# A change to a kernel

A Trainium2 kernel in raw Bass for eight cores. Each change is traced through the code before it is run; then its result is given, and at the end why.

## The inputs

From the reference program:

~~~python
kernel_name = 'mk_recurrent_d1_jaxref_2048_d39b8a'
def setup_inputs(seed: int = 0):
    np.random.seed(seed)
    _w = jnp.asarray
    def _L0_attn_setup():
        import jax, jax.numpy as jnp
        import numpy as np
        B, L, C, K = (4, 1024, 32, 64)
        key = jax.random.key(seed)
        k1, k2, k3, k4, k5 = jax.random.split(key, 5)
        scale = 1.0 / np.sqrt(K)
        return {'x': jax.random.normal(k1, (B, L, C * K), dtype=jnp.float32), 'Wqkv': jax.random.normal(k2, (C, K, 3 * K), dtype=jnp.float32) * scale, 'bqkv': jax.random.normal(k3, (C, 3 * K), dtype=jnp.float32) * 0.02, 'Wout': jax.random.normal(k4, (K, K), dtype=jnp.float32) * scale, 'bout': jax.random.normal(k5, (K,), dtype=jnp.float32) * 0.02}
    _L0_attn_in = _L0_attn_setup()
    def _L0_ffn_setup():
        import jax, jax.numpy as jnp
        import numpy as np
        HIDDEN = 2048
        INTER = 8192
        B, S = (4, 1024)
        def _qmatmul(x, w_int8, scale):
            y = jnp.einsum('bsh,ho->bso', x, w_int8.astype(x.dtype))
            return y * scale
        key = jax.random.key(seed)
        ks = jax.random.split(key, 7)
        x = jax.random.normal(ks[0], (B, S, HIDDEN), dtype=jnp.float32)
        w_gate = jax.random.randint(ks[1], (HIDDEN, INTER), -128, 128, dtype=jnp.int32).astype(jnp.int8)
        w_up = jax.random.randint(ks[2], (HIDDEN, INTER), -128, 128, dtype=jnp.int32).astype(jnp.int8)
        w_down = jax.random.randint(ks[3], (INTER, HIDDEN), -128, 128, dtype=jnp.int32).astype(jnp.int8)
        s_gate = jax.random.uniform(ks[4], (INTER,), dtype=jnp.float32) * 0.02 + 0.001
        s_up = jax.random.uniform(ks[5], (INTER,), dtype=jnp.float32) * 0.02 + 0.001
        s_down = jax.random.uniform(ks[6], (HIDDEN,), dtype=jnp.float32) * 0.02 + 0.001
        return {'x': x, 'w_gate': w_gate, 'w_up': w_up, 'w_down': w_down, 's_gate': s_gate, 's_up': s_up, 's_down': s_down}
    _L0_ffn_in = _L0_ffn_setup()
    _d = {
        "L0_attn_x": _L0_attn_in["x"],
        "L0_attn_Wqkv": _L0_attn_in["Wqkv"],
        "L0_attn_bqkv": _L0_attn_in["bqkv"],
        "L0_attn_Wout": _L0_attn_in["Wout"],
        "L0_attn_bout": _L0_attn_in["bout"],
        "L0_ffn_w_gate": _L0_ffn_in["w_gate"],
        "L0_ffn_w_up": _L0_ffn_in["w_up"],
        "L0_ffn_w_down": _L0_ffn_in["w_down"],
        "L0_ffn_s_gate": _L0_ffn_in["s_gate"],
        "L0_ffn_s_up": _L0_ffn_in["s_up"],
        "L0_ffn_s_down": _L0_ffn_in["s_down"],
    }
    _x0 = _d["L0_attn_x"]
    _d["L0_attn_x"] = jax.random.normal(jax.random.fold_in(jax.random.key(seed), 1), (4, 4096, 2048), dtype=_x0.dtype)
    del _x0
    return _d
~~~

## The kernel

This version passes the check below. Parts that the changes do not touch are left out, as marked.

~~~python
import numpy as np
import concourse.bass as bass
import concourse.mybir as mybir
from concourse.bass_utils import run_bass_kernel_spmd
from contextlib import ExitStack
F32 = mybir.dt.float32
BF16 = mybir.dt.bfloat16
I8 = mybir.dt.int8
AF = mybir.ActivationFunctionType
ALU = mybir.AluOpType
N_CORES = 8
D = 2048
CH = 16
NE = 32
M = 64
J = 16
NTOK = 2048
TT = 512
NTT = NTOK // TT
NS = NTOK // 64
NG = NS * 8
NU = M * NTT
NB = NTT * 4 * 4 * 4
EPS = 1e-5
def host_pack(inputs):
# ... lines 26 to 59 left out
    sd_col = np.ascontiguousarray(sd.reshape(J, 128).T)
    return x, dict(wqkv_pk=wqkv_pk, bqkv_col=bqkv_col, wout_pk=wout_pk, bout_col=bout_col,
                   wgu_pk=wgu_pk, wd_pk=wd_pk, sg_col=sg_col, su_col=su_col, sd_col=sd_col)
MF = 12
UNITS = ([(m, tt, tt * MF + m) for tt in range(NTT) for m in range(MF)]
         + [(m, tt, 3 * MF + m) for m in range(MF, M - 2) for tt in range(NTT)]
         + [(m, tt, 3 * MF + m) for tt in range(NTT) for m in (M - 2, M - 1)])
LOADS = {ld: m for m, tt, ld in UNITS}
NLD = len(LOADS)
LAST_OF_LD = {ld: u for u, (m, tt, ld) in enumerate(UNITS)}
U0 = 4
NSLOT = NU + NB // 2
SLOW = 12
RATE = 1.399
Q_SLOT = 28
def by_dve(x):
    return x % 8 in (1, 3, 4, 5, 7)
def dve_chunks(x):
    return len([1 for i in range(x) if by_dve(i)])
def ln_slot(ti):
    return 2 + 2 * (ti - 4)
def slot_of(t):
    return U0 + 2 * t if t < SLOW else U0 + 2 * SLOW + int((t - SLOW) * RATE)
GROUPS_AT = [[] for _ in range(NSLOT + 1)]
for _t in range(NG + 5):
    GROUPS_AT[slot_of(_t)].append(_t)
def build_program():
    nc = bass.Bass("TRN2", target_bir_lowering=False)
    x_tm = nc.dram_tensor("x_tm", [NTOK, D], F32, kind="ExternalInput").ap()
    x_fm = nc.dram_tensor("x_fm", [D, NTOK], F32, kind="ExternalInput").ap()
    wqkv_in = nc.dram_tensor("wqkv_pk", [128, 48 * 128], F32, kind="ExternalInput").ap()
    bqkv_in = nc.dram_tensor("bqkv_col", [128, 48], F32, kind="ExternalInput").ap()
    wout_in = nc.dram_tensor("wout_pk", [128, 64], F32, kind="ExternalInput").ap()
    bout_in = nc.dram_tensor("bout_col", [128, 1], F32, kind="ExternalInput").ap()
    wgu_in = nc.dram_tensor("wgu_pk", [M, 128, 2 * CH * 128], I8, kind="ExternalInput").ap()
    wd_in = nc.dram_tensor("wd_pk", [J, 128, M * 128], I8, kind="ExternalInput").ap()
    sg_in = nc.dram_tensor("sg_col", [128, M], F32, kind="ExternalInput").ap()
    su_in = nc.dram_tensor("su_col", [128, M], F32, kind="ExternalInput").ap()
    sd_in = nc.dram_tensor("sd_col", [128, J], F32, kind="ExternalInput").ap()
    y_fm = nc.dram_tensor("y_fm", [D, NTOK], F32, kind="ExternalOutput").ap()
    fuse_d = nc.dram_tensor("fuse_d", [NTT, 128, M * TT], BF16, kind="Internal").ap()
    qkv_d = nc.dram_tensor("qkv_d", [NS, 128, 64 * 64], BF16, kind="Internal").ap()
    s_d = nc.dram_tensor("s_d", [NS, 128, J * 64], BF16, kind="Internal").ap()
    with ExitStack() as ctx:
        def sb(name, shape, dt):
            return ctx.enter_context(nc.sbuf_tensor(name, shape, dt))
        def sem(name):
            return ctx.enter_context(nc.semaphore(name))
        xn = sb("xn", [128, CH * NTOK], BF16)
        wring = sb("wring", [128, 2 * 4096], BF16)
        E_b = sb("E_b", [128, 6 * 4096], BF16)
        zl1 = sb("zl1", [128, 2048], BF16)
# ... lines 112 to 116 left out
        sig = sb("sig", [128, 3 * TT], BF16)
        gs = sb("gs", [128, 4 * TT], BF16)
        us = sb("us", [128, 3 * TT], BF16)
        wqkv_b = sb("wqkv_b", [128, 48 * 128], BF16)
        wout_b = sb("wout_b", [128, 64], BF16)
        ident = sb("ident", [128, 128], BF16)
        s_stage = sb("s_stage", [128, 2 * J * 64], BF16)
        fin = sb("fin", [128, 4096], F32)
        xnb1 = sb("xnb1", [128, D], BF16)
        lnz = sb("lnz", [128, 2 * 128], F32)
        rz = sb("rz", [128, 2 * 128], BF16)
# ... lines 128 to 139 left out
        lnv = sb("lnv", [128, 2], F32)
        rstd = sb("rstd", [128, 2], F32)
        nb = sb("nb", [128, 2], F32)
        pb = [ctx.enter_context(nc.psum_tensor(f"pb{i}", [128, 512], F32)) for i in range(8)]
        e_f32 = E_b[:].bitcast(F32)
        fin_bf = fin[:].bitcast(BF16)
        xt = ([e_f32[:, i * 2048:(i + 1) * 2048] for i in range(4)]
              + [fin[:, (i % 2) * 2048:(i % 2 + 1) * 2048] for i in range(12)])
        xnb = [qkv[:, i * 2048:(i + 1) * 2048] for i in range(4)] + [xnb1[:, :]] * 12
        def stage(f):
            if f < 12:
                return E_b[:, f * 2048:(f + 1) * 2048]
            return fin_bf[:, (f % 4) * 2048:(f % 4 + 1) * 2048]
        xfin = [fin[:, i * 512:(i + 1) * 512] for i in range(4)]
        sfin = [fin_bf[:, 4096 + i * 2048:4096 + (i + 1) * 2048] for i in range(2)]
        d_small = sem("d_small")
        d_wqkv = [sem(f"d_wqkv{i}") for i in range(3)]
        d_wout = sem("d_wout")
        d_x = [sem(f"d_x{i}") for i in range(6)]
        d_w = [sem(f"d_w{i}") for i in range(2)]
        d_wd = [sem(f"d_wd{i}") for i in range(4)]
        d_fst = [sem(f"d_fst{i}") for i in range(4)]
        d_sp0 = sem("d_spf")
        d_sp = [sem(f"d_sp{i}") for i in range(4)]
        d_acc = [sem(f"d_acc{i}") for i in range(6)]
        d_sub = [sem(f"d_sub{i}") for i in range(2)]
        d_s = [sem(f"d_s{i}") for i in range(2)]
        d_fq = [sem(f"d_fq{i}") for i in range(4)]
        d_sfin = [sem(f"d_sfin{i}") for i in range(2)]
        d_xfin = [sem(f"d_xfin{i}") for i in range(4)]
        d_y = [sem(f"d_y{i}") for i in range(4)]
        g_ident = sem("g_ident")
        a_ln = sem("a_ln")
        a_xt = sem("a_xt")
        a_q = sem("a_q")
        a_ffn = sem("a_ffn")
        a_exp = sem("a_exp")
        a_rz = sem("a_rz")
        a_s = sem("a_s")
        a_dn = sem("a_dn")
        v_const = sem("v_const")
        v_bn = sem("v_bn")
        v_xt = sem("v_xt")
        v_q = sem("v_q")
        v_max = sem("v_max")
        v_S = sem("v_S")
        v_msub = sem("v_msub")
        v_l1 = sem("v_l1")
        v_l2 = sem("v_l2")
        v_l3 = sem("v_l3")
        v_u = sem("v_u")
        v_uE = sem("v_uE")
        v_fuse = sem("v_fuse")
        v_fa = sem("v_fa")
        v_fin = sem("v_fin")
        p_t = sem("p_t")
        p_q = sem("p_q")
        p_ffn = sem("p_ffn")
        p_z = sem("p_z")
        p_ctx = sem("p_ctx")
        p_wd = sem("p_wd")
        def j_of(n):
            return n % 16
        def x_sem(ti):
            return d_x[ti] if ti < 4 else d_x[4 + ti % 2]
        def spills_before(f):
            return 16 * (6 * (f // 12 - 1) + (0, 4, 5)[f % 12 // 4])
        def x_count(ti):
            return 16 if ti < 4 else 16 * ((ti - 4) // 2 + 1)
        def t_bank(ti, f):
            return pb[(4 * ti + f) % 8] if ti < 4 else pb[7]
        def t_fill(u):
            return [(ti, f) for ti in range(4, 16) for f in range(4) if ln_slot(ti) + 2 + f // 2 == u]
        def gs_out(n):
            if n < 48:
                return gs[:, (n % 3) * TT:(n % 3 + 1) * TT]
            return wqkv_b[:, (n % 12) * TT:(n % 12 + 1) * TT]
        def sync_engine(e):
            for dst, src in ((bias_c, bqkv_in), (bout_c, bout_in), (sg_c, sg_in), (su_c, su_in), (sd_c, sd_in)):
                e.dma_start(out=dst[:], in_=src).then_inc(d_small, 16)
            def spill(sp):
                tt, f = sp // 12, sp % 12
                done = d_sp0 if tt == 0 else d_sp[sp % 4]
                e.wait_ge(a_q, 4 * (sp + 1) - dve_chunks(min(4 * (sp + 1), 48)))
                if tt == 0:
                    e.wait_ge(v_q, dve_chunks(4 * (sp + 1)))
                dst = qkv_d[tt * 8:(tt + 1) * 8].rearrange("s p f -> p s f")
                src = stage(sp).rearrange("p (s f) -> p s f", s=8)
                if f < 4:
                    for h in (0, 1):
                        for r in (0, 1):
                            o = (16 * h + 4 * f) * 64
                            e.dma_start(out=dst[64 * r:64 * r + 64, :, o:o + 256],
                                        in_=src[64 * h:64 * h + 64]).then_inc(done, 16)
                else:
                    o = (f + 4) * 256
                    e.dma_start(out=dst[:, :, o:o + 256], in_=src).then_inc(done, 16)
            def load_sub(s):
                tt = s // 8
                if s >= 2:
                    e.wait_ge(v_u, 8 * (s - 1))
                if tt == 0:
                    e.wait_ge(d_sp0, 16 * 24)
                else:
                    for i in range(4):
                        e.wait_ge(d_sp[i], 16 * 6 * tt)
                e.dma_start(out=qkv[:, (s % 2) * 4096:(s % 2 + 1) * 4096], in_=qkv_d[s]).then_inc(d_sub[s % 2], 16)
            def store_fuse(u):
                m, tt = UNITS[u][:2]
                e.wait_ge(v_fuse, 2 * (u + 1))
                e.dma_start(out=fuse_d[tt, :, m * TT:(m + 1) * TT],
                            in_=gs[:, (u % 4) * TT:(u % 4 + 1) * TT]).then_inc(d_fst[u % 4], 16)
            def store_s(s):
                e.wait_ge(a_s, 2 * (s + 1))
                e.dma_start(out=s_d[s], in_=s_stage[:, (s % 2) * 1024:(s % 2 + 1) * 1024]).then_inc(d_s[s % 2], 16)
            def load_fuse(tt, q):
                if tt == 0:
                    last = max(u for u, (m, t, ld) in enumerate(UNITS) if t == 0 and m // 16 == q)
                    for i in range(4):
                        n = len([u for u in range(last + 1) if u % 4 == i])
                        e.wait_ge(d_fst[i], 16 * n)
                    e.wait_ge(p_ffn, NU - 8 + 2 * (q + 1))
                else:
                    if q == 0 and tt == 1:
                        for i in range(4):
                            e.wait_ge(d_fst[i], 16 * len([u for u in range(NU) if u % 4 == i]))
                    e.wait_ge(p_wd, ((tt - 1) * 4 + 3) * 16 + q * 4 + 4)
                e.dma_start(out=xn[:, q * 8192:(q + 1) * 8192],
                            in_=fuse_d[tt, :, q * 8192:(q + 1) * 8192]).then_inc(d_fq[q], 16)
            def load_sfin(gr):
                tt, jg = gr // 4, gr % 4
                if gr >= 2:
                    e.wait_ge(v_fin, 8 * (gr - 1))
                e.wait_ge(d_s[0], 16 * 4 * (tt + 1))
                e.wait_ge(d_s[1], 16 * 4 * (tt + 1))
                e.dma_start(
                    out=sfin[gr % 2].rearrange("p (s f) -> p s f", s=8),
                    in_=s_d[tt * 8:(tt + 1) * 8, :, jg * 256:(jg + 1) * 256].rearrange("s p f -> p s f"),
                ).then_inc(d_sfin[gr % 2], 16)
            def load_xfin(n):
                tt, j = n // J, j_of(n)
                if n >= 4:
                    e.wait_ge(d_y[n % 4], 16 * (n // 4))
                e.dma_start(out=xfin[n % 4],
                            in_=x_fm[j * 128:(j + 1) * 128, tt * TT:(tt + 1) * TT]).then_inc(d_xfin[n % 4], 16)
            def store_y(n):
                tt, j = n // J, j_of(n)
                e.wait_ge(v_fin, 2 * (n + 1))
                e.dma_start(out=y_fm[j * 128:(j + 1) * 128, tt * TT:(tt + 1) * TT],
                            in_=xfin[n % 4]).then_inc(d_y[n % 4], 16)
            for u in range(NSLOT + 4):
                if u < 3:
                    for sp in range(4 * u, 4 * u + 4):
                        spill(sp)
                if u == 3:
                    load_sub(0)
                    load_sub(1)
                if 2 <= u < NU + 2:
                    store_fuse(u - 2)
                X = 48 + u - 1 - Q_SLOT
                if 48 <= X < 192 and X % 4 == 3:
                    spill(X // 4)
                for s in range(2, NS):
                    if slot_of(8 * (s - 1) + 3) + 1 == u:
                        load_sub(s)
                for s in range(NS):
                    if slot_of(8 * s + 12) + 1 == u:
                        store_s(s)
                for q in range(4):
                    if u == NU - 8 + 2 * q + 2:
                        load_fuse(0, q)
                if u >= NU:
                    b0 = 2 * (u - NU)
                    tt, jg, q = b0 // 64, b0 // 16 % 4, b0 // 4 % 4
                    if jg == 3 and b0 % 4 == 2 and tt < 3:
                        load_fuse(tt + 1, q)
                    gr = b0 // 16
                    if b0 % 16 == 0 and gr < 12:
                        load_sfin(gr)
                    if b0 == 8:
                        for n in range(4):
                            load_xfin(n)
                    if b0 % 16 in (0, 2, 4, 6) and 1 <= gr <= 12:
                        n = 4 * (gr - 1) + b0 % 16 // 2
                        store_y(n)
                        load_xfin(n + 4)
            load_sfin(12)
            load_sfin(13)
            for gr in range(12, 16):
                for n in range(4 * gr, 4 * gr + 4):
                    store_y(n)
                    if n + 4 < 64:
                        load_xfin(n + 4)
                if gr + 2 < 16:
                    load_sfin(gr + 2)
            for i in range(4):
                e.wait_ge(d_y[i], 16 * 16)
        def scalar_engine(e):
            def norm(ti):
                b = ti % 2
                e.activation(lnv[:, b:b + 1], mv[:, 2 * b + 1:2 * b + 2], AF.Ln,
                             bias=eps_c[:, :])._wait_ge(v_bn, 6 * (ti + 1)).then_inc(a_ln, 1)
                e.activation(rstd[:, b:b + 1], lnv[:, b:b + 1], AF.Exp,
                             scale=-0.5)._wait_ge(a_ln, 4 * ti + 1).then_inc(a_ln, 1)
                e.activation(nb[:, b:b + 1], nmean[:, b:b + 1], AF.Identity,
                             scale=rstd[:, b:b + 1])._wait_ge(a_ln, 4 * ti + 2).then_inc(a_ln, 1)
                if ti >= 5:
                    e.wait_ge(p_t, 4 * ti)
                e.activation(xnb[ti], xt[ti], AF.Identity, bias=nb[:, b:b + 1],
                             scale=rstd[:, b:b + 1])._wait_ge(a_ln, 4 * ti + 3).then_inc(a_ln, 1)
            def evict_t(ti, f):
                o = ti // 4 * 8192 + f * 4 * TT
                dst = xn[:, o:o + 4 * TT].rearrange("p (c n) -> p c n", c=4)
                e.activation(dst[:, :, (ti % 4) * 128:(ti % 4 + 1) * 128],
                             t_bank(ti, f)[:, 0:512].rearrange("p (c n) -> p c n", c=4),
                             AF.Copy)._wait_ge(p_t, 4 * ti + f + 1).then_inc(a_xt, 1)
            def evict_q(X):
                x, f = X % 48, X // 4
                if x % 4 == 0 and f >= 16:
                    e.wait_ge(d_sp[f % 4], spills_before(f))
                bank = pb[4 + X % 4] if X < 48 else pb[7]
                dst = stage(f).rearrange("p (s c n) -> p s c n", s=8, c=4)[:, :, x % 4, :]
                e.activation(dst, bank[:, 0:512].rearrange("p (s n) -> p s n", s=8), AF.Identity,
                             bias=bias_c[:, x:x + 1],
                             scale=0.125 if 16 <= x < 32 else 1.0)._wait_ge(p_q, X + 1).then_inc(a_q, 1)
            def evict_unit(u):
                m, b, g, r = UNITS[u][0], u % 2, u % 4, u % 3
                e_b = e32[:, b * TT:(b + 1) * TT]
                gate, up = pb[2 * b][:, 0:TT], pb[2 * b + 1][:, 0:TT]
                e.wait_ge(p_ffn, u + 1)
                o = e.activation(e_b, gate, AF.Relu, bias=lim_c[:, :], scale=sg_c[:, m:m + 1])
                if u >= 2:
                    o._wait_ge(a_ffn, 6 * (u - 1))
                o.then_inc(a_ffn, 1)
                o = e.activation(gs[:, g * TT:(g + 1) * TT], gate, AF.Identity, scale=sg_c[:, m:m + 1])
                if u >= 4:
                    o._wait_ge(d_fst[g], 16 * (u // 4))
                o.then_inc(a_ffn, 1)
                e.activation(e_b, e_b, AF.Exp, bias=lim_c[:, :],
                             scale=-1.0)._wait_ge(a_ffn, 6 * u + 1).then_inc(a_ffn, 1)
                o = e.activation(us[:, r * TT:(r + 1) * TT], up, AF.Identity, scale=su_c[:, m:m + 1])
                if u >= 3:
                    o._wait_ge(v_fuse, 2 * (u - 2))
                o.then_inc(a_ffn, 1)
                e.activation(e_b, e_b, AF.Ln, bias=ones_c[:, :])._wait_ge(a_ffn, 6 * u + 3).then_inc(a_ffn, 1)
                e.activation(sig[:, r * TT:(r + 1) * TT], e_b, AF.Exp,
                             scale=-1.0)._wait_ge(a_ffn, 6 * u + 5).then_inc(a_ffn, 1)
            def evict_down(n):
                j, b = j_of(n), n % 2
                e_b = e32[:, b * TT:(b + 1) * TT]
                bank = pb[n % 4][:, 0:TT]
                e.wait_ge(p_wd, (n // 4) * 16 + 13 + n % 4)
                if n >= 2:
                    e.wait_ge(v_fa, n - 1)
                if n < 3:
                    e.wait_ge(v_fuse, 2 * NU)
                    e.wait_ge(d_fst[n], 16 * len([u for u in range(NU) if u % 4 == n]))
                elif n < 48:
                    e.wait_ge(v_fin, 2 * (n - 2))
                elif n < 60:
                    e.wait_ge(p_q, 192)
                else:
                    e.wait_ge(v_fin, 2 * (n - 11))
                o = e.activation(e_b, bank, AF.Relu, bias=lim_c[:, :], scale=sd_c[:, j:j + 1])
                if n >= 2:
                    o._wait_ge(a_dn, 5 * (n - 1))
                o.then_inc(a_dn, 1)
                e.activation(gs_out(n), bank, AF.Identity, scale=sd_c[:, j:j + 1]).then_inc(a_dn, 1)
                e.activation(e_b, e_b, AF.Exp, bias=lim_c[:, :],
                             scale=-1.0)._wait_ge(a_dn, 5 * n + 1).then_inc(a_dn, 1)
                e.activation(e_b, e_b, AF.Ln, bias=ones_c[:, :])._wait_ge(a_dn, 5 * n + 3).then_inc(a_dn, 1)
                e.activation(sig[:, b * TT:(b + 1) * TT], e_b, AF.Exp,
                             scale=-1.0)._wait_ge(a_dn, 5 * n + 4).then_inc(a_dn, 1)
            def recip(t):
                z = (t % 2) * 128
                e.activation(lnz[:, z:z + 128], pb[6][:, z:z + 128], AF.Ln)._wait_ge(p_z, t + 1).then_inc(a_rz, 1)
                if t >= 2:
                    e.wait_ge(v_u, t - 1)
                e.activation(rz[:, z:z + 128], lnz[:, z:z + 128], AF.Exp,
                             scale=-1.0)._wait_ge(a_rz, 2 * t + 1).then_inc(a_rz, 1)
            def exp_group(t):
                ev = E_b[:, (t % 6) * 4096:(t % 6 + 1) * 4096]
                e.activation(ev, ev, AF.Exp)._wait_ge(v_msub, t + 1).then_inc(a_exp, 1)
            def evict_s(s):
                if s >= 2:
                    e.wait_ge(d_s[s % 2], 16 * (s // 2))
                for h in (0, 1):
                    o = (s % 2) * 1024 + h * 512
                    e.activation(s_stage[:, o:o + 512], pb[4 + h][:, 0:512], AF.Identity,
                                 bias=bout_c[:, :])._wait_ge(p_ctx, 8 * (s + 1)).then_inc(a_s, 1)
            e.wait_ge(v_const, 3)
            norm(0)
# ... lines 432 to 438 left out
            for u in range(NSLOT + 1):
                X = 48 + u - 1 - Q_SLOT
                if 48 <= X < 192:
                    evict_q(X)
                if 1 <= u <= NU:
                    evict_unit(u - 1)
                if u < 3:
# ... lines 446 to 451 left out
                for ti in range(4, 16):
                    if ln_slot(ti) + 1 == u:
                        norm(ti)
                if u > NU:
                    for b in (2 * (u - 1 - NU), 2 * (u - 1 - NU) + 1):
                        if b // 4 % 4 == 3:
                            evict_down(b // 16 * 4 + b % 4)
                for t in GROUPS_AT[u]:
                    if 0 <= t - 2 < NG:
                        recip(t - 2)
                    if t < NG:
                        exp_group(t)
                    if t >= 5 and (t - 5) % 8 == 7:
# ... lines 465 to 468 left out
        def vector_engine(e):
# ... lines 470 to 472 left out
            def stats(ti):
                b = ti % 2
                e.wait_ge(x_sem(ti), x_count(ti))
                if ti >= 2:
                    e.wait_ge(a_ln, 4 * (ti - 1))
                for c in range(4):
                    e.bn_stats(bst[:, b * 24 + c * 6:b * 24 + c * 6 + 6],
                               xt[ti][:, c * 512:(c + 1) * 512]).then_inc(v_bn, 1)
                e.bn_aggr(mv[:, 2 * b:2 * b + 2],
                          bst[:, b * 24:(b + 1) * 24])._wait_ge(v_bn, 6 * ti + 4).then_inc(v_bn, 1)
                e.tensor_scalar_mul(nmean[:, b:b + 1], mv[:, 2 * b:2 * b + 1],
                                    -1.0)._wait_ge(v_bn, 6 * ti + 5).then_inc(v_bn, 1)
            def evict_t(ti, f):
                o = ti // 4 * 8192 + f * 4 * TT
                dst = xn[:, o:o + 4 * TT].rearrange("p (c n) -> p c n", c=4)
                e.tensor_copy(dst[:, :, (ti % 4) * 128:(ti % 4 + 1) * 128],
                              t_bank(ti, f)[:, 0:512].rearrange("p (c n) -> p c n", c=4),
                              )._wait_ge(p_t, 4 * ti + f + 1).then_inc(v_xt, 1)
            def evict_q(x):
                f = x // 4
                dst = stage(f).rearrange("p (s c n) -> p s c n", s=8, c=4)[:, :, x % 4, :]
                src = pb[4 + x % 4][:, 0:512].rearrange("p (s n) -> p s n", s=8)
                if 16 <= x < 32:
                    o = e.tensor_scalar(dst, src, 0.125, bias_c[:, x:x + 1], ALU.mult, ALU.add)
                else:
                    o = e.tensor_scalar(dst, src, bias_c[:, x:x + 1], None, ALU.add)
                o._wait_ge(p_q, x + 1).then_inc(v_q, 1)
            def fuse_gate(u):
                b, g = u % 3, u % 4
                g_v = gs[:, g * TT:(g + 1) * TT]
                e.tensor_tensor(g_v, g_v, sig[:, b * TT:(b + 1) * TT],
                                ALU.mult)._wait_ge(a_ffn, 6 * (u + 1)).then_inc(v_fuse, 1)
            def fuse_up(u):
                b, g = u % 3, u % 4
                g_v = gs[:, g * TT:(g + 1) * TT]
                e.tensor_tensor(g_v, g_v, us[:, b * TT:(b + 1) * TT],
                                ALU.mult)._wait_ge(v_fuse, 2 * u + 1).then_inc(v_fuse, 1)
            def gate_out(n):
                b = n % 2
                e.tensor_tensor(gs_out(n), gs_out(n), sig[:, b * TT:(b + 1) * TT],
                                ALU.mult)._wait_ge(a_dn, 5 * (n + 1)).then_inc(v_fa, 1)
            def final(n):
                gr = n // 4
                s_v = sfin[gr % 2].rearrange("p (s j n) -> p s j n", s=8, j=4)[:, :, n % 4, :]
                e.wait_ge(d_sfin[gr % 2], 16 * (gr // 2 + 1))
                g_3 = gs_out(n).rearrange("p (s n) -> p s n", s=8)
                e.tensor_tensor(g_3, g_3, s_v, ALU.mult)._wait_ge(v_fa, n + 1).then_inc(v_fin, 1)
                e.wait_ge(d_xfin[n % 4], 16 * (n // 4 + 1))
                e.tensor_tensor(xfin[n % 4], gs_out(n), xfin[n % 4],
                                ALU.add)._wait_ge(v_fin, 2 * n + 1).then_inc(v_fin, 1)
            def maxima(s):
                o = (s % 2) * 4096
                w = 13 * s
                k3 = qkv[:, o:o + 2048]
                e.wait_ge(d_sub[s % 2], 16 * (s // 2 + 1))
                if s:
                    e.wait_ge(v_l2, 8 * s - 1)
                    e.wait_ge(v_msub, 8 * s)
                hi, lo = zl1[:, 0:1024], zl1[:, 1024:2048]
                e.tensor_tensor(hi, k3[:, 0:1024], k3[:, 1024:2048], ALU.max).then_inc(v_max, 1)
                e.tensor_tensor(lo, k3[:, 0:1024], k3[:, 1024:2048], ALU.min).then_inc(v_max, 1)
                for i, n in enumerate((512, 256, 128, 64)):
                    e.tensor_tensor(hi[:, 0:n], hi[:, 0:n], hi[:, n:2 * n],
                                    ALU.max)._wait_ge(v_max, w + 2 * i + 1).then_inc(v_max, 1)
                    e.tensor_tensor(lo[:, 0:n], lo[:, 0:n], lo[:, n:2 * n],
                                    ALU.min)._wait_ge(v_max, w + 2 * i + 2).then_inc(v_max, 1)
                q3 = qkv[:, o + 2048:o + 3072].rearrange("p (i n) -> p i n", i=CH)
                hb = hi[:, 0:64].unsqueeze(1).broadcast_to([128, CH, 64])
                lb = lo[:, 0:64].unsqueeze(1).broadcast_to([128, CH, 64])
                m3 = smax[:, :].rearrange("p (i n) -> p i n", i=CH)
                t3 = zl2[:, 0:1024].rearrange("p (i n) -> p i n", i=CH)
                if s:
                    e.wait_ge(v_l3, 8 * s - 1)
                e.tensor_tensor(m3, q3, hb, ALU.mult)._wait_ge(v_max, w + 9).then_inc(v_max, 1)
                e.tensor_tensor(t3, q3, lb, ALU.mult)._wait_ge(v_max, w + 10).then_inc(v_max, 1)
                e.tensor_tensor(m3, m3, t3, ALU.max)._wait_ge(v_max, w + 12).then_inc(v_max, 1)
            def scores(t):
                s, i = t // 8, t % 8
                o = (s % 2) * 4096
                ev = E_b[:, (t % 6) * 4096:(t % 6 + 1) * 4096].rearrange("p (i e n) -> p i e n", i=2, e=NE)
                q4 = qkv[:, o + 2048 + i * 128:o + 2048 + (i + 1) * 128].rearrange(
                    "p (i n) -> p i n", i=2).unsqueeze(2).broadcast_to([128, 2, NE, 64])
                k4 = qkv[:, o:o + 2048].rearrange("p (e n) -> p e n", e=NE).unsqueeze(1).broadcast_to(
                    [128, 2, NE, 64])
                if t >= 6:
                    e.wait_ge(p_ctx, t - 5)
                e.tensor_tensor(ev, q4, k4, ALU.mult).then_inc(v_S, 1)
            def subtract(t):
                s, i = t // 8, t % 8
                ev = E_b[:, (t % 6) * 4096:(t % 6 + 1) * 4096].rearrange("p (i e n) -> p i e n", i=2, e=NE)
                m4 = smax[:, i * 128:(i + 1) * 128].rearrange(
                    "p (i n) -> p i n", i=2).unsqueeze(2).broadcast_to([128, 2, NE, 64])
                if i == 0:
                    e.wait_ge(v_max, 13 * (s + 1))
                e.tensor_tensor(ev, ev, m4, ALU.subtract)._wait_ge(v_S, t + 1).then_inc(v_msub, 1)
            def halve1(t):
                ev = E_b[:, (t % 6) * 4096:(t % 6 + 1) * 4096].rearrange("p (i f) -> p i f", i=2)
                l1 = zl1[:, :].rearrange("p (i f) -> p i f", i=2)
                if t:
                    e.wait_ge(v_l2, t)
                if t % 8 == 7 and t + 1 < NG:
                    e.wait_ge(v_max, 13 * ((t + 1) // 8 + 1))
                e.tensor_tensor(l1, ev[:, :, 0:1024], ev[:, :, 1024:2048],
                                ALU.add)._wait_ge(a_exp, t + 1).then_inc(v_l1, 1)
            def halve2(t):
                l1 = zl1[:, :].rearrange("p (i f) -> p i f", i=2)
                l2 = zl2[:, :].rearrange("p (i f) -> p i f", i=2)
                if t:
                    e.wait_ge(v_l3, t)
                e.tensor_tensor(l2, l1[:, :, 0:512], l1[:, :, 512:1024],
                                ALU.add)._wait_ge(v_l1, t + 1).then_inc(v_l2, 1)
            def halve3(t):
                l2 = zl2[:, :].rearrange("p (i f) -> p i f", i=2)
                l3 = zl3[:, (t % 2) * 512:(t % 2 + 1) * 512].rearrange("p (i f) -> p i f", i=2)
                if t >= 2:
                    e.wait_ge(p_z, t - 1)
                e.tensor_tensor(l3, l2[:, :, 0:256], l2[:, :, 256:512],
                                ALU.add)._wait_ge(v_l2, t + 1).then_inc(v_l3, 1)
            def weight(t):
                s, i = t // 8, t % 8
                o = (s % 2) * 4096 + 3072 + i * 128
                if t:
                    e.wait_ge(v_uE, t)
                e.tensor_tensor(u_b[:, :], qkv[:, o:o + 128], rz[:, (t % 2) * 128:(t % 2 + 1) * 128],
                                ALU.mult)._wait_ge(a_rz, 2 * (t + 1)).then_inc(v_u, 1)
            def weigh(t):
                ev = E_b[:, (t % 6) * 4096:(t % 6 + 1) * 4096].rearrange("p (i e n) -> p i e n", i=2, e=NE)
                u4 = u_b[:, :].rearrange("p (i n) -> p i n", i=2).unsqueeze(2).broadcast_to([128, 2, NE, 64])
                e.tensor_tensor(ev, ev, u4, ALU.mult)._wait_ge(v_u, t + 1).then_inc(v_uE, 1)
# ... lines 602 to 623 left out
            n_fa = 0
            for t in range(NG + 3):
                if t % 8 == 0 and t < NG:
                    maxima(t // 8)
                fused = []
                while n_fuse < NU and n_fuse <= slot_of(t) - 2:
                    fused.append(n_fuse)
                    n_fuse += 1
                if t < NG:
                    scores(t)
                for u in fused[:1]:
                    fuse_gate(u)
                if t < NG:
                    subtract(t)
                for u in fused[:1]:
                    fuse_up(u)
                for u in range(slot_of(t - 1) + 1 if t else U0, slot_of(t) + 1):
                    for ti in range(4, 16):
                        if ln_slot(ti) == u:
                            stats(ti)
                while n_fa < 60 and NU + (n_fa // 4 * 16 + 12 + n_fa % 4) // 2 + 1 <= slot_of(t):
                    gate_out(n_fa)
                    if n_fa < 48:
                        final(n_fa)
                    n_fa += 1
                if 0 <= t - 1 < NG:
                    halve1(t - 1)
                for u in fused[1:]:
                    fuse_gate(u)
                if t >= 3:
                    weight(t - 3)
                if 0 <= t - 1 < NG:
                    halve2(t - 1)
                for u in fused[1:]:
                    fuse_up(u)
                if 0 <= t - 1 < NG:
                    halve3(t - 1)
                if t >= 3:
# ... lines 662 to 668 left out
        def tensor_engine(e):
            def transpose(ti, f):
                if f == 0:
                    e.wait_ge(a_ln, 4 * (ti + 1))
                if ti >= 4:
                    e.wait_ge(a_xt, 8 + 4 * (ti - 4) + f)
                    e.wait_ge(a_q, 48 - dve_chunks(48))
                    e.wait_ge(v_q, dve_chunks(48))
                elif ti >= 2:
                    e.wait_ge((a_xt, v_xt)[f % 2], 2 * (ti - 2) + f // 2 + 1)
                for li in range(4):
                    c = 4 * f + li
                    o = e.matmul(t_bank(ti, f)[:, li * 128:(li + 1) * 128], xnb[ti][:, c * 128:(c + 1) * 128],
                                 ident[:, :], start=True, stop=True)
                o.then_inc(p_t, 1)
            def qkv_chunk(X):
                tt, x = X // 48, X % 48
                if X < 48:
                    bank = pb[4 + x % 4]
                    if x >= 4 and by_dve(x - 4):
                        e.wait_ge(v_q, dve_chunks(x - 3))
                    elif x >= 4:
                        e.wait_ge(a_q, x - 3 - dve_chunks(x - 3))
                else:
                    bank = pb[7]
                    e.wait_ge(a_q, X - dve_chunks(48))
                    e.wait_ge(a_xt, 56)
                c = x % 16
                if X in (16, 32):
                    e.wait_ge(d_wqkv[X // 16], 16)
                e.matmul(bank[:, 0:512], wqkv_b[:, x * 128:(x + 1) * 128],
                         xn[:, tt * 8192 + c * TT:tt * 8192 + (c + 1) * TT],
                         start=True, stop=True).then_inc(p_q, 1)
            def gate_up(u, c):
                m, tt, ld = UNITS[u]
                w = (ld % 2) * 4096
                rv = xn[:, tt * 8192 + c * TT:tt * 8192 + (c + 1) * TT]
                e.matmul(pb[2 * (u % 2)][:, 0:TT], wring[:, w + c * 128:w + (c + 1) * 128], rv,
                         start=(c == 0), stop=(c == CH - 1))
                o = e.matmul(pb[2 * (u % 2) + 1][:, 0:TT], wring[:, w + (CH + c) * 128:w + (CH + c + 1) * 128], rv,
                             start=(c == 0), stop=(c == CH - 1))
                if c == CH - 1:
                    o.then_inc(p_ffn, 1)
            def unit_start(u):
                m, tt, ld = UNITS[u]
                e.wait_ge(d_w[ld % 2], 16 * (ld // 2 + 1))
                if u % MF == 0 and u < NTT * MF:
                    e.wait_ge(a_xt, 8 + 16 * tt)
                    e.wait_ge(v_xt, 8)
                if u >= 2:
                    e.wait_ge(a_ffn, 6 * (u - 2) + 4)
            def down_block(b):
                tt, jg, q, jj = b // 64, b // 16 % 4, b // 4 % 4, b % 4
                n = b // 16 * 4 + jj
                if b % 4 == 0 and jg == 0:
                    e.wait_ge(d_fq[q], 16 * (tt + 1))
                if q == 0:
                    if n < 4:
                        e.wait_ge(a_ffn, 6 * NU)
                    else:
                        e.wait_ge(a_dn, 5 * (n - 4) + 2)
                e.wait_ge(d_wd[b % 4], 16 * (b // 4 + 1))
                for mi in range(16):
                    o = e.matmul(pb[jj][:, 0:TT], wring[:, (b % 4) * 2048 + mi * 128:(b % 4) * 2048 + (mi + 1) * 128],
                                 xn[:, q * 8192 + mi * TT:q * 8192 + (mi + 1) * TT],
                                 start=(q == 0 and mi == 0), stop=(q == 3 and mi == 15))
                o.then_inc(p_wd, 1)
            def sums(t):
                e.wait_ge(v_l3, t + 1)
                if t:
                    e.wait_ge(a_rz, 2 * t - 1)
                l3 = zl3[:, (t % 2) * 512:(t % 2 + 1) * 512].rearrange("p (i e n) -> p i e n", i=2, e=4)
                for k in range(4):
                    o = e.matmul(pb[6][:, (t % 2) * 128:(t % 2 + 1) * 128], ident[:, :], l3[:, :, k, :],
                                 start=(k == 0), stop=(k == 3))
                o.then_inc(p_z, 1)
            def project(t):
                s, i = t // 8, t % 8
                e.wait_ge(d_acc[t % 6], 16 * (t // 6 + 1))
                if i == 0 and s:
                    e.wait_ge(a_s, 2 * s)
                c4 = E_b[:, (t % 6) * 4096:(t % 6) * 4096 + 2048].rearrange("p (h j n) -> p h j n", j=16, h=2)
                for g in (0, 1):
                    for h in (0, 1):
                        o = e.matmul(pb[4 + g][64 * h:64 * h + 64, 0:512], wout_b[:, :],
                                     c4[:, h, 8 * g:8 * g + 8, :], start=(i == 0), stop=(i == 7),
                                     tile_position=(0, 64 * h))
                o.then_inc(p_ctx, 1)
            e.wait_ge(g_ident, 2)
            for ti in range(4):
                for f in range(4):
                    transpose(ti, f)
            for u in range(NSLOT):
                if u < NU:
                    unit_start(u)
                    if u == 0:
                        e.wait_ge(d_wqkv[0], 16)
                        e.wait_ge(d_wout, 16)
                    for c in range(CH):
# ... lines 768 to 774 left out
                        if c == 7:
                            for t in GROUPS_AT[u]:
                                if 0 <= t - 5 < NG:
                                    project(t - 5)
                                if 0 <= t - 2 < NG:
                                    sums(t - 2)
                    if 48 <= 48 + u - Q_SLOT < 192:
                        qkv_chunk(48 + u - Q_SLOT)
                else:
                    down_block(2 * (u - NU))
                    for t in GROUPS_AT[u]:
                        if 0 <= t - 5 < NG:
                            project(t - 5)
                        if 0 <= t - 2 < NG:
                            sums(t - 2)
                    down_block(2 * (u - NU) + 1)
        def gpsimd_engine(e):
            def load_x(ti):
                e.dma_start(out=xt[ti], in_=x_tm[ti * 128:(ti + 1) * 128, :]).then_inc(x_sem(ti), 16)
            def load_w(ld):
                if ld >= 2:
                    e.wait_ge(p_ffn, LAST_OF_LD[ld - 2] + 1)
                e.dma_start(out=wring[:, (ld % 2) * 4096:(ld % 2 + 1) * 4096],
                            in_=wgu_in[LOADS[ld]]).then_inc(d_w[ld % 2], 16)
            for ti in range(4):
                load_x(ti)
            e.memset(ident[:, :], 0.0).then_inc(g_ident, 1)
            e.affine_select(ident[:, :], ident[:, :], pattern=[[-1, 128]], compare_op=ALU.not_equal, fill=1.0,
                            base=0, channel_multiplier=1)._wait_ge(g_ident, 1).then_inc(g_ident, 1)
            load_w(0)
            e.dma_start(out=wqkv_b[:, 0:2048], in_=wqkv_in[:, 0:2048]).then_inc(d_wqkv[0], 16)
            e.dma_start(out=wout_b[:, :], in_=wout_in).then_inc(d_wout, 16)
            load_w(1)
            for i in (1, 2):
                e.dma_start(out=wqkv_b[:, i * 2048:(i + 1) * 2048],
                            in_=wqkv_in[:, i * 2048:(i + 1) * 2048]).then_inc(d_wqkv[i], 16)
            load_x(4)
            load_x(5)
            def load_wd(b):
                jg, q, jj = b // 16 % 4, b // 4 % 4, b % 4
                if b < 4:
                    e.wait_ge(p_ffn, LAST_OF_LD[NLD - 2 + b // 2] + 1)
                else:
                    e.wait_ge(p_wd, b - 3)
                e.dma_start(out=wring[:, (b % 4) * 2048:(b % 4 + 1) * 2048],
                            in_=wd_in[jg * 4 + jj][:, q * 2048:(q + 1) * 2048]).then_inc(d_wd[b % 4], 16)
            def add_pair(t):
                b = (t % 6) * 4096
                e.wait_ge(v_uE, t + 1)
                e.dma_start(out=E_b[:, b:b + 2048], in_=E_b[:, b + 2048:b + 4096],
                            accum_op=ALU.add).then_inc(d_acc[t % 6], 16)
            for u in range(1, NSLOT):
                for ld in range(2, NLD):
                    if LAST_OF_LD[ld - 2] + 1 == u:
                        load_w(ld)
                for ti in range(6, 16):
                    if ln_slot(ti - 2) + 2 == u:
                        e.wait_ge(a_ln, 4 * (ti - 1))
                        load_x(ti)
                first = 2 * (u - NU) + 3
                if u == NU:
                    for b in range(3):
                        load_wd(b)
                if u >= NU and first < NB:
                    load_wd(first)
                for t in GROUPS_AT[u - 1]:
                    if 0 <= t - 3 < NG:
                        add_pair(t - 3)
                if u >= NU and first + 1 < NB:
                    load_wd(first + 1)
        block = ctx.enter_context(nc.Block())
        @block.sync
        def _(e):
            sync_engine(e)
        @block.vector
        def _(e):
            vector_engine(e)
        @block.scalar
        def _(e):
            scalar_engine(e)
        @block.tensor
        def _(e):
            tensor_engine(e)
        @block.gpsimd
        def _(e):
            gpsimd_engine(e)
    return nc
def kernel(**inputs):
    x, shared = host_pack(inputs)
    nc = build_program()
    in_maps = []
    for i in range(N_CORES):
        xc = x[i * NTOK:(i + 1) * NTOK]
        m = dict(x_tm=np.ascontiguousarray(xc), x_fm=np.ascontiguousarray(xc.T))
        m.update(shared)
        in_maps.append(m)
    res = run_bass_kernel_spmd(nc, in_maps, core_ids=list(range(N_CORES)))
    outs = [np.ascontiguousarray(np.asarray(res.results[i]["y_fm"]).T) for i in range(N_CORES)]
    return np.concatenate(outs, axis=0).reshape(4, 4096, D).astype(np.float32)
~~~

## The check

Each version is built for the chip and then run in the instruction-level simulator with its race detector on. The run must end, and the outputs must be finite and agree with the reference within bounds. A version can fail by a data race, a semaphore race, a deadlock, NaN or inf, wrong values, a read of memory that it has not written, or a refusal by the build. The simulator fills memory that was never written with NaN and refuses most reads of bytes that still belong to an earlier tile. The race detector takes semaphore waits and drains, with what follows from them, as order. Queue order serves between TensorE's matmuls and transposes, except in the row-tile case below; on another engine it does not order a compute instruction's write after an earlier compute instruction's read, whatever the distance. It also counts as data races, when nothing orders them, two engines on one PSUM bank and 32-partition quadrant, reads included; two matmuls from different row tiles of one tiling mode into one bank and quadrant; and two Pool instructions in which different Q7 cores both read or both write the same 16 partitions, the cores being counted from each operand's start partition. A wait on an engine's compute instruction covers its earlier compute instructions. Most reads of SBUF or PSUM bytes last written under another tensor's name are refused, padding included.

## Change 1, to the kernel above

~~~diff
--- before.py
+++ after.py
@@ -157,7 +157,7 @@
         d_wout = sem("d_wout")
         d_x = [sem(f"d_x{i}") for i in range(6)]
         d_w = [sem(f"d_w{i}") for i in range(2)]
-        d_wd = [sem(f"d_wd{i}") for i in range(4)]
+        d_wd = [sem(f"d_wd{i}") for i in range(5)]
         d_fst = [sem(f"d_fst{i}") for i in range(4)]
         d_sp0 = sem("d_spf")
         d_sp = [sem(f"d_sp{i}") for i in range(4)]
@@ -198,6 +198,10 @@
         p_z = sem("p_z")
         p_ctx = sem("p_ctx")
         p_wd = sem("p_wd")
+        def wd_room(b):
+            if b % 5 == 4:
+                return xnb1
+            return wring[:, (b % 5) * 2048:(b % 5 + 1) * 2048]
         def j_of(n):
             return n % 16
         def x_sem(ti):
@@ -213,7 +217,13 @@
         def gs_out(n):
             if n < 48:
                 return gs[:, (n % 3) * TT:(n % 3 + 1) * TT]
-            return wqkv_b[:, (n % 12) * TT:(n % 12 + 1) * TT]
+            if n < 60:
+                return wqkv_b[:, (n % 12) * TT:(n % 12 + 1) * TT]
+            return gs[:, (n % 4) * TT:(n % 4 + 1) * TT]
+        def x_out(n):
+            if n < 48:
+                return xfin[n % 4]
+            return e_f32[:, (n % 16) * TT:(n % 16 + 1) * TT]
         def sync_engine(e):
             for dst, src in ((bias_c, bqkv_in), (bout_c, bout_in), (sg_c, sg_in), (su_c, su_in), (sd_c, sd_in)):
                 e.dma_start(out=dst[:], in_=src).then_inc(d_small, 16)
@@ -278,15 +288,17 @@
                 ).then_inc(d_sfin[gr % 2], 16)
             def load_xfin(n):
                 tt, j = n // J, j_of(n)
-                if n >= 4:
+                if n == 48:
+                    e.wait_ge(p_ctx, NG)
+                elif 4 <= n < 48:
                     e.wait_ge(d_y[n % 4], 16 * (n // 4))
-                e.dma_start(out=xfin[n % 4],
+                e.dma_start(out=x_out(n),
                             in_=x_fm[j * 128:(j + 1) * 128, tt * TT:(tt + 1) * TT]).then_inc(d_xfin[n % 4], 16)
             def store_y(n):
                 tt, j = n // J, j_of(n)
                 e.wait_ge(v_fin, 2 * (n + 1))
                 e.dma_start(out=y_fm[j * 128:(j + 1) * 128, tt * TT:(tt + 1) * TT],
-                            in_=xfin[n % 4]).then_inc(d_y[n % 4], 16)
+                            in_=x_out(n)).then_inc(d_y[n % 4], 16)
             for u in range(NSLOT + 4):
                 if u < 3:
                     for sp in range(4 * u, 4 * u + 4):
@@ -322,14 +334,15 @@
                     if b0 % 16 in (0, 2, 4, 6) and 1 <= gr <= 12:
                         n = 4 * (gr - 1) + b0 % 16 // 2
                         store_y(n)
-                        load_xfin(n + 4)
+                        if n < 44:
+                            load_xfin(n + 4)
             load_sfin(12)
+            for n in range(48, 64):
+                load_xfin(n)
             load_sfin(13)
             for gr in range(12, 16):
                 for n in range(4 * gr, 4 * gr + 4):
                     store_y(n)
-                    if n + 4 < 64:
-                        load_xfin(n + 4)
                 if gr + 2 < 16:
                     load_sfin(gr + 2)
             for i in range(4):
@@ -396,10 +409,10 @@
                     e.wait_ge(d_fst[n], 16 * len([u for u in range(NU) if u % 4 == n]))
                 elif n < 48:
                     e.wait_ge(v_fin, 2 * (n - 2))
-                elif n < 60:
+                elif n == 48:
                     e.wait_ge(p_q, 192)
-                else:
-                    e.wait_ge(v_fin, 2 * (n - 11))
+                elif n == 60:
+                    e.wait_ge(v_fin, 2 * 48)
                 o = e.activation(e_b, bank, AF.Relu, bias=lim_c[:, :], scale=sd_c[:, j:j + 1])
                 if n >= 2:
                     o._wait_ge(a_dn, 5 * (n - 1))
@@ -518,7 +531,7 @@
                 g_3 = gs_out(n).rearrange("p (s n) -> p s n", s=8)
                 e.tensor_tensor(g_3, g_3, s_v, ALU.mult)._wait_ge(v_fa, n + 1).then_inc(v_fin, 1)
                 e.wait_ge(d_xfin[n % 4], 16 * (n // 4 + 1))
-                e.tensor_tensor(xfin[n % 4], gs_out(n), xfin[n % 4],
+                e.tensor_tensor(x_out(n), gs_out(n), x_out(n),
                                 ALU.add)._wait_ge(v_fin, 2 * n + 1).then_inc(v_fin, 1)
             def maxima(s):
                 o = (s % 2) * 4096
@@ -727,9 +740,10 @@
                         e.wait_ge(a_ffn, 6 * NU)
                     else:
                         e.wait_ge(a_dn, 5 * (n - 4) + 2)
-                e.wait_ge(d_wd[b % 4], 16 * (b // 4 + 1))
+                e.wait_ge(d_wd[b % 5], 16 * (b // 5 + 1))
+                room = wd_room(b)
                 for mi in range(16):
-                    o = e.matmul(pb[jj][:, 0:TT], wring[:, (b % 4) * 2048 + mi * 128:(b % 4) * 2048 + (mi + 1) * 128],
+                    o = e.matmul(pb[jj][:, 0:TT], room[:, mi * 128:(mi + 1) * 128],
                                  xn[:, q * 8192 + mi * TT:q * 8192 + (mi + 1) * TT],
                                  start=(q == 0 and mi == 0), stop=(q == 3 and mi == 15))
                 o.then_inc(p_wd, 1)
@@ -814,10 +828,12 @@
                 jg, q, jj = b // 16 % 4, b // 4 % 4, b % 4
                 if b < 4:
                     e.wait_ge(p_ffn, LAST_OF_LD[NLD - 2 + b // 2] + 1)
+                elif b == 4:
+                    e.wait_ge(p_t, 64)
                 else:
-                    e.wait_ge(p_wd, b - 3)
-                e.dma_start(out=wring[:, (b % 4) * 2048:(b % 4 + 1) * 2048],
-                            in_=wd_in[jg * 4 + jj][:, q * 2048:(q + 1) * 2048]).then_inc(d_wd[b % 4], 16)
+                    e.wait_ge(p_wd, b - 4)
+                e.dma_start(out=wd_room(b)[:, 0:2048],
+                            in_=wd_in[jg * 4 + jj][:, q * 2048:(q + 1) * 2048]).then_inc(d_wd[b % 5], 16)
             def add_pair(t):
                 b = (t % 6) * 4096
                 e.wait_ge(v_uE, t + 1)
@@ -831,9 +847,9 @@
                     if ln_slot(ti - 2) + 2 == u:
                         e.wait_ge(a_ln, 4 * (ti - 1))
                         load_x(ti)
-                first = 2 * (u - NU) + 3
+                first = 2 * (u - NU) + 4
                 if u == NU:
-                    for b in range(3):
+                    for b in range(4):
                         load_wd(b)
                 if u >= NU and first < NB:
                     load_wd(first)
~~~

### Trace

1. The hunks in order.
 - `d_wd` grows from 4 semaphores to 5.
 - `wd_room(b)` is new: four 2048-column slots of `wring`, with `xnb1` as the fifth.
 - `gs_out`: n 48..59 stay in `wqkv_b`, and n 60..63 move to `gs` slot n%4. `x_out` is new: n<48 uses `xfin`, n>=48 uses `e_f32`, a view of `E_b`.
 - `load_xfin`: n=48 waits `p_ctx`, n 49..63 wait for nothing. `store_y` uses `x_out`.
 - Sync loop: the in-loop reload stops at 47, and all of 48..63 are loaded in a row after `load_sfin(12)`. The tail reload is removed.
 - `evict_down`: `p_q` only at n=48, `v_fin` 96 only at n=60.
 - `final` uses `x_out`.
 - `down_block` and `load_wd` use index b%5, with waits `p_wd` b-4 and, for b=4, `p_t` 64.
 - Gpsimd loop: `first` is one larger, and four blocks are preloaded.

2. Weight ring: which waits free each slot? Block b=5 goes to slot 0 after `p_wd` >= 1, so block 0 has been read. b=9 goes to `xnb1` after `p_wd` >= 5, so block 4 is done. b=255 waits 251, so block 250 is done, and 250%5 = 0 = 255%5. The matmul side waits `d_wd[b % 5]` at `16 * (b // 5 + 1)`: 16 for b=0 and 4, 32 for b=5, 832 for b=255. Each reload follows the block that waited for the previous load on that semaphore, so only one DMA per semaphore is in flight. The counts are sound.

3. Is `xnb1` free at b=4? It is read only by transposes with ti 4..15, and `p_t` reaches 64 after 16 tiles of 4. The ScalarE writes came before those transposes by `a_ln`. For b 0..3 the `wring` halves wait on the last two gate/up loads' final units, two 2048-column slots per half. Closed. The slices `room[:, ...]` and `wd_room(b)[:, 0:2048]` stay inside 2048 columns, and the cast DMA remains on the Pool queue, where the Trainium skill on DMA puts casts.

4. Can the Pool queue stall? At slot NU+k it issues b=2k+4 (wait 2k, previously b=2k+3 with wait 2k), then `add_pair`, then b=2k+5 (wait 2k+1, previously 2k+4 with wait 2k+1). The thresholds at each place are unchanged, so no new cycle arises. At k=0, b=5 waits for block 0, whose weights were loaded earlier in the same queue.

5. `gs_out` for 60..63: are the old users of `gs` done? Slots 0..2 were last used by n=45,46,47. `e.wait_ge(v_fin, 2 * 48)` at n=60 covers both instructions of final 47, and n 61..63 follow in the same ScalarE queue after that wait. Slot 3 was last used by unit stores on `d_fst[3]`. `load_fuse(1, 0)` waits all four `d_fst` counts on sync before its DMA; `d_fq[0]` then gates tt=1's blocks, and `p_wd` reaches `evict_down(63)`. The chain is complete, and VectorE's fuse writes preceded those stores.

6. The removed `p_q` waits: n 49..59 are queued on ScalarE behind n=48, which waits `p_q` 192. All reads of `wqkv_b` are over by then. The twelve slots take 6144 columns, exactly the tensor's width.

7. `x_out`, space and previous owners: n%16 is 0..15, so fp32 columns 0..8191, which are bf16 columns 0..16383, ring slots 0..3 of `E_b`. `E_b` holds 24576 bf16 columns, so it fits. `p_ctx` >= NG = 256 means `project(255)` is done. Each project waited `d_acc`, which waited `v_uE`, which followed exp and scores. The DMA reads and writes of the ring are thus over. The bytes are loaded under the same tensor name before `final` reads them.

8. Does waiting on `p_ctx` in the sync queue block anything? `load_sfin(12)` needs `v_fin` 88, which is final 43. Group 260, carrying the last project, sits at slot 28 + int(248*1.399) = 374, below NSLOT = 384. Finals 44..47 need `sfin` and `xfin` loads already issued in the loop. `load_sfin(13)`, after the sixteen loads, needs `v_fin` 96, and no project needs that. Nothing closes a loop.

9. The semaphores of the sixteen loads. `load_xfin(n)` ends `.then_inc(d_xfin[n % 4], 16)`. The new loop is `for n in range(48, 64): load_xfin(n)`, and only n=48 waits. So n=48, 52, 56 and 60 are issued on sync with no wait between them, all incrementing `d_xfin[0]`; likewise 49/53/57/61 on index 1, and so on. Before the change, load n+4 waited `d_y[n % 4]` for store n, which followed final n, which had itself waited on load n. Loads of one index were therefore one at a time.

10. The matching wait is in `final`: `e.wait_ge(d_xfin[n % 4], 16 * (n // 4 + 1))`. For n=48 it is 208. Loads 0..44 of index 0 give 12*16 = 192, so 16 more are wanted, while four DMAs worth 64 are pending. Is it certain that load 48's increments meet 208? The Trainium skill on DMA says that completion is not first-in first-out per issuing engine, and that each participating SDMA engine posts its own +1. Some of the sixteen can come from loads 52, 56 or 60, so 208 can be reached while part of load 48 has not landed; only n=60 at 256 names the full total. Index 1 to 3 repeat this.

11. Could some other wait make VectorE arrive after all sixteen loads? Final 48 waits `d_sfin[0]` at 16*7, which is load 12, issued before the x loads. It then waits `v_fa` and `d_xfin`. Final 52 waits `d_sfin[1]` for load 13, issued after the x loads, but final 52 comes after final 48's wait at 208. None of these waits names a completed load of 52, 56 or 60 before the wait at 208. The ambiguity stays open.

12. `d_y`: the stores from 44 on have no intermediate waits, but the only later wait is the final 16*16, the total per index, so it is unambiguous. `xfin` slots 0..3 are not reused after 47.

13. Weighing. The bodies left out do not bear on `d_xfin`, as its loads and waits are printed. The ring, `gs`, `E_b` and queue changes hold. The forecast is a semaphore race on `d_xfin`: the wait at 208 for final 48 can be met by increments of four in-flight loads. The early read of `e_f32` that could follow is the consequence of that same fault, so the semaphore finding ranks first.

Verdict before the run: it fails with a semaphore race (chance of passing: 4 in 100).

### Result

The version failed with a semaphore race.

~~~text
SemaphoreRace: DVE (I-5907) waits for semaphore $143 d_xfin0 >= 208, which can be met by SP (I-1240) (incremented it to 208) and also by SP (I-1252) (incremented it to 256): on hardware the wait may pass after either.
~~~

## Trying a fix

Steps 9 to 11 found this fault: DVE I-5907 is final 48 waiting for `d_xfin0` >= 208, SP I-1240 is load 48, and SP I-1252, ending at 256, is load 60. Each late load needs its own semaphore, which also mends indices 1 to 3 and keeps sixteen in flight.

~~~diff
--- before.py
+++ after.py
@@ -167,5 +167,5 @@
         d_fq = [sem(f"d_fq{i}") for i in range(4)]
         d_sfin = [sem(f"d_sfin{i}") for i in range(2)]
-        d_xfin = [sem(f"d_xfin{i}") for i in range(4)]
+        d_xfin = [sem(f"d_xfin{i}") for i in range(20)]
         d_y = [sem(f"d_y{i}") for i in range(4)]
         g_ident = sem("g_ident")
@@ -225,4 +225,6 @@
                 return xfin[n % 4]
             return e_f32[:, (n % 16) * TT:(n % 16 + 1) * TT]
+        def x_done(n):
+            return d_xfin[n % 4] if n < 48 else d_xfin[n - 44]
         def sync_engine(e):
             for dst, src in ((bias_c, bqkv_in), (bout_c, bout_in), (sg_c, sg_in), (su_c, su_in), (sd_c, sd_in)):
@@ -294,5 +296,5 @@
                     e.wait_ge(d_y[n % 4], 16 * (n // 4))
                 e.dma_start(out=x_out(n),
-                            in_=x_fm[j * 128:(j + 1) * 128, tt * TT:(tt + 1) * TT]).then_inc(d_xfin[n % 4], 16)
+                            in_=x_fm[j * 128:(j + 1) * 128, tt * TT:(tt + 1) * TT]).then_inc(x_done(n), 16)
             def store_y(n):
                 tt, j = n // J, j_of(n)
@@ -531,5 +533,5 @@
                 g_3 = gs_out(n).rearrange("p (s n) -> p s n", s=8)
                 e.tensor_tensor(g_3, g_3, s_v, ALU.mult)._wait_ge(v_fa, n + 1).then_inc(v_fin, 1)
-                e.wait_ge(d_xfin[n % 4], 16 * (n // 4 + 1))
+                e.wait_ge(x_done(n), 16 * (n // 4 + 1) if n < 48 else 16)
                 e.tensor_tensor(x_out(n), gs_out(n), x_out(n),
                                 ALU.add)._wait_ge(v_fin, 2 * n + 1).then_inc(v_fin, 1)
~~~

Loads 48 to 63 use indices 4 to 19, one each, and their finals wait for 16, the whole total. Loads 0 to 47 keep their four semaphores and serial order. The declarations grow by sixteen to about 97, which should fit above the base implied by $143. The remaining risk is a data race in the `E_b`, `gs` or `xnb1` reuse hidden by the first error; the printed chains for all three appear closed. Chance of passing: 89 in 100.

The patched version passed the check.

The pass confirms the patch under the simulator's checks; the patched version was not run on a chip. It cures the fault: all sixteen loads stay in flight, and each final waits for the whole total of its load. "Each late load needs its own semaphore" is too strong: loads may share one where the wait names their full total. The price is sixteen more semaphores, 97 declared in all; no overlap is lost.

## Why change 1 failed

A count shows that a DMA has landed only if it cannot be reached while part of that DMA is outstanding. The message names two increments that can each meet the one wait, and the Trainium skill on DMA gives the reason: it says that DMAs from one issuer need not complete in order and that two in flight on one semaphore can fill a count early. Before the change, the `d_y` wait in `load_xfin` protected these lines. By that page a chip could add stale or half-landed `e_f32` data (not run).

The trace in hindsight. The forecast was right. Steps 9 and 10 decided it, and step 11 rightly found that none of the waits names a completed load of 52, 56 or 60 before the wait at 208. Recounted: 16, 32 and 832 on `d_wd`, 374 for the slot of group 260, `v_fin` 88 and 96, and the 16384 of 24576 columns agree with the code. One detail of step 4 is false: at k=0 the first load is now b=4 with `p_t` 64, where b=3 waited `p_ffn`; the other thresholds are unchanged, and its conclusion is untouched. Step 5's chain for slot 3 used printed waits. The patched version keeps the weight ring, `gs`, `E_b` and `d_y` changes, so the checker raised no objection to those closings; that settles nothing about the chip.

To carry over. When a change lifts the wait that kept DMAs on one semaphore apart, check each waiter on it: a count is safe only if it cannot be reached until the DMAs that the waiter needs have landed in full.
